# A change to a kernel

A Trainium2 kernel in Tile. Each change is traced through the code before it is run; then its result is given, and at the end why.

## The inputs

From the reference program:

~~~python
kernel_name = 'mk_prb_d2_jaxref_r4_923ec0'
~~~

The reference program's inputs, by name, type and shape:

~~~text
L0_attn_X: float32 [2, 1024, 512]
L0_attn_Wq: float32 [512, 512]
L0_attn_Wk: float32 [512, 512]
L0_attn_Wv: float32 [512, 512]
L0_attn_Wo: float32 [512, 512]
L0_ffn_w_gate: float32 [2048, 512]
L0_ffn_w_up: float32 [2048, 512]
L0_ffn_w_down: float32 [512, 2048]
L1_attn_Wq: float32 [512, 512]
L1_attn_Wk: float32 [512, 512]
L1_attn_Wv: float32 [512, 512]
L1_attn_Wo: float32 [512, 512]
L1_ffn_gate_w: float32 [1408, 512]
L1_ffn_up_w: float32 [1408, 512]
L1_ffn_down_w: float32 [512, 1408]
L1_ffn_gate_s: float32 [1408]
L1_ffn_up_s: float32 [1408]
L1_ffn_down_s: float32 [512]
~~~

## The kernel

This version passes the check below.

~~~python
from contextlib import ExitStack
import numpy as np
import concourse.bass as bass
import concourse.tile as tile
from concourse import mybir
from concourse.bass import ts
from concourse.masks import make_identity
from concourse._compat import with_exitstack
F32 = mybir.dt.float32
AF = mybir.ActivationFunctionType
ALU = mybir.AluOpType
AX = mybir.AxisListType
PSUM = bass.MemoryType.PSUM
DRAM = bass.MemoryType.DRAM
P = 128
B, T, D, H = 2, 1024, 512, 16
DH = D // H
NT = B * T
TB = 512
QC = T // P
DC = D // P
HG = P // DH
NG = H // HG
QB = 256
NQB = T // QB
SQ = 32
NSQ = QB // SQ
EPS = 1e-5
SCALE = DH ** -0.5
MASKED = -(2.0 ** 100)
HIDDEN = (2048 // P, 1408 // P)
SLICE = 2
LAG = 5
SWAP = ([d ^ 1 for d in range(DH)], [(d + DH // 2) % DH for d in range(DH)])
@with_exitstack
def two_layers(ctx: ExitStack, tc: tile.TileContext, x_in, attn_w, ffn_w, ffn_s, rope, out):
    nc = tc.nc
    ctx.enter_context(tc.manual_schedule())
    def pool(name, bufs, space=None):
        return ctx.enter_context(tc.tile_pool(name=name, bufs=bufs, **({"space": space} if space else {})))
    const = pool("const", 1)
    xp = pool("xp", 1)
    wqk_p = pool("wqk", 1)
    wv_p = pool("wv", 1)
    wo_p = pool("wo", 2)
    tab_p = pool("tab", 1)
    wgu_p = pool("wgu", 2)
    ws_p = pool("ws", 1)
    wd_p = pool("wd", 2 * SLICE)
    hp = pool("hp", 4 * SLICE)
    q_p = pool("q", 3)
    k_p = pool("k", 2)
    op = pool("op", 5)
    tp = pool("tp", 2 * (LAG + 1))
    acc_p = pool("acc", 1)
    mb_p = pool("mb", 2)
    t5_p = pool("t5", 4)
    tmp = pool("tmp", 2)
    small = pool("small", 2)
    dram = pool("dram", 4, DRAM)
    xd = pool("xd", 1, DRAM)
    p_st = pool("p_st", 2, PSUM)
    p_av = pool("p_av", 1, PSUM)
    p_x = pool("p_x", 1, PSUM)
    p_m = pool("p_m", 2, PSUM)
    ident = const.tile([P, P], F32, tag="ident", name="ident")
    make_identity(nc, ident)
    eps = const.tile([P, 1], F32, tag="eps", name="eps")
    nc.gpsimd.memset(eps, EPS)
    ones = const.tile([P, DH], F32, tag="ones", name="ones")
    nc.gpsimd.memset(ones, 1.0)
    gate_s, up_s, down_s = ffn_s
    gs = const.tile([P, gate_s.shape[1]], F32, tag="gs", name="gs")
    us = const.tile([P, up_s.shape[1]], F32, tag="us", name="us")
    ds_ = const.tile([P, D], F32, tag="ds", name="ds")
    phases = [(layer, b) for layer in range(2) for b in range(B)]
    x_mid = [xd.tile([P, D], F32, tag=f"xm{t}", name=f"xm{t}") for t in range(NT // P)]
    x, xnT, xs, oT, qT, kT, v, tables = {}, {}, {}, {}, {}, {}, {}, {}
    def source(ph, t):
        layer, b = phases[ph]
        return x_in[ts(b * QC + t, P), :] if layer == 0 else x_mid[b * QC + t]
    stats, raw_x = {}, {}
    def load_raw(ph, t):
        if ph == 0:
            raw_x[ph, t] = x[ph, t]
            return
        raw_x[ph, t] = tmp.tile([P, D], F32, tag="xs", name=f"xr{ph}_{t}")
        nc.sync.dma_start(out=raw_x[ph, t], in_=source(ph, t))
    def ln_stats(ph, t):
        tb, q = divmod(t, 4)
        if q == 0:
            stats[ph, tb] = small.tile([P, 4, 2], F32, tag="mv", name=f"mv{ph}_{tb}")
        st = small.tile([P, 6], F32, tag="st", name=f"st{ph}_{t}")
        nc.vector.bn_stats(st, raw_x.pop((ph, t)))
        nc.vector.bn_aggr(stats[ph, tb][:, q, :], st)
        if q == 3:
            rstd = small.tile([P, 4], F32, tag="rstd", name=f"rstd{ph}_{tb}")
            nc.scalar.activation(rstd, stats[ph, tb][:, :, 1], AF.Sqrt, bias=eps)
            nc.vector.reciprocal(rstd, rstd)
            stats[ph, tb] = (stats[ph, tb], rstd)
    normed = {}
    def ln_scale(ph, t):
        tb, q = divmod(t, 4)
        mv, rstd = stats[ph, tb]
        s = raw_x.pop((ph, t))
        n = tmp.tile([P, D], F32, tag="xs", name=f"xn{t}") if ph == 0 else s
        nc.vector.tensor_scalar(n, s, mv[:, q, 0:1], rstd[:, q : q + 1], ALU.subtract, ALU.mult)
        normed[ph, t] = n
    def ln_transpose(ph, t):
        tb, q = divmod(t, 4)
        if q == 0:
            xnT[ph, tb] = xp.tile([P, DC, TB], F32, tag=f"xnT{tb}", name=f"xnT{ph}_{tb}")
        s = normed.pop((ph, t))
        tr = p_m.tile([P, DC, P], F32, tag="m", name=f"tr{ph}_{t}")
        for c in range(DC):
            nc.tensor.transpose(tr[:, c, :], s[:, ts(c, P)], ident)
        nc.scalar.copy(xnT[ph, tb][:, :, ts(q, P)], tr)
        if tb == 1:
            ln_sums(ph, q)
    def ln_sums(ph, q):
        if q == 0:
            xs[ph] = [xp.tile([P, 2, TB], F32, tag=f"xs{n}", name=f"xs{n}_{ph}") for n in (1, 2, 4)]
        t1, t2, t4 = (t[:, :, ts(q, P)] for t in xs[ph])
        b11, b21 = (xnT[ph, 0][:, 2 * c : 2 * c + 2, ts(q, P)] for c in range(2))
        b12, b22 = (xnT[ph, 1][:, 2 * c : 2 * c + 2, ts(q, P)] for c in range(2))
        nc.gpsimd.tensor_tensor(t1, b12, b11, ALU.subtract)
        nc.gpsimd.tensor_tensor(t2, b22, t1, ALU.subtract)
        nc.gpsimd.tensor_tensor(t4, b21, t2, ALU.subtract)
    def ln_last_sum(ph):
        for c in range(2):
            b12, b22 = xnT[ph, 1][:, c, :], xnT[ph, 1][:, 2 + c, :]
            nc.gpsimd.tensor_tensor(b12, b22, b12, ALU.subtract)
    class Unit:
        def sums(self):
            a, b = self.weights()
            self.s12 = ws_p.tile([P, 2, 2, P], F32, tag="ws12", name=f"ws12{self.name}")
            nc.gpsimd.tensor_tensor(self.s12[:, 0], b[:, 0:2, :], b[:, 2:4, :], ALU.add)
            nc.gpsimd.tensor_tensor(self.s12[:, 1], self.s12[:, 0], a[:, 0:2, :], ALU.subtract)
        def more_sums(self):
            a, b = self.weights()
            self.s4 = ws_p.tile([P, 2, P], F32, tag="ws4", name=f"ws4{self.name}")
            nc.gpsimd.tensor_tensor(self.s4, a[:, 2:4, :], self.s12[:, 1], ALU.subtract)
            nc.gpsimd.tensor_tensor(b[:, 0:2, :], a[:, 0:2, :], b[:, 0:2, :], ALU.subtract)
        def product(self, bank, a, b, start=False):
            for c in range(2):
                nc.tensor.matmul(
                    bank,
                    a[:, c, :],
                    b[:, c, :],
                    start=(start and c == 0),
                    stop=(c == 1),
                    skip_group_check=True,
                )
        def first(self):
            self.begin()
            a, _ = self.weights()
            x0 = xnT[self.ph, 0]
            self.x = p_x.tile([P, TB], F32, tag="x", name=f"ux{self.name}")
            self.product(self.x, a[:, 0:2], x0[:, 0:2], start=True)
            one = keep(self.x, f"p1{self.name}")
            z = p_m.tile([P, TB], F32, tag="m", name=f"uz{self.name}")
            self.product(z, a[:, 2:4], x0[:, 2:4], start=True)
            self.c11(z, one)
        def second(self):
            t1, t2, _ = xs[self.ph]
            self.product(self.x, self.s12[:, 1], t2)
            self.u = keep(self.x, f"u{self.name}")
            self.y = p_m.tile([P, TB], F32, tag="m", name=f"uy{self.name}")
            self.product(self.y, self.s12[:, 0], t1, start=True)
            self.p5 = keep(self.y, f"p5{self.name}")
        def third(self, nxt):
            _, b = self.weights()
            x1 = xnT[self.ph, 1]
            self.product(self.x, b[:, 0:2], x1[:, 0:2])
            if nxt:
                nxt.sums()
            nc.vector.tensor_tensor(self.p5, self.x, self.p5, ALU.add)
            self.c22(self.p5)
            self.product(self.y, self.s4, x1[:, 2:4])
            self.c12(self.y, self.u)
        def fourth(self, nxt):
            _, b = self.weights()
            self.product(self.x, b[:, 2:4], xs[self.ph][2])
            if nxt:
                nxt.more_sums()
            self.c21(self.x)
    def keep(bank, name):
        t = t5_p.tile([P, TB], F32, tag="t5", name=name)
        nc.scalar.copy(t, bank)
        return t
    wqk = {}
    def load_wqk(ph, g, which):
        layer, _ = phases[ph]
        w = wqk_p.tile([P, DC, P], F32, tag=f"w{which}", name=f"w{which}{ph}_{g}")
        src = attn_w[layer]["qk".index(which)]
        nc.sync.dma_start(out=w, in_=src[:, ts(g, P)].rearrange("(c p) e -> p c e", p=P))
        wqk[ph, g, which] = w
    def load_next_wqk(ph, g, which):
        if (ph, g) != (len(phases) - 1, NG - 1):
            load_wqk(*((ph, g + 1) if g + 1 < NG else (ph + 1, 0)), which)
    turned = {}
    def rotated(ph, g, which, half, raw):
        layer, _ = phases[ph]
        turned[ph, g] = turned.get((ph, g), 0) + 1
        name = f"{which}{ph}_{g}_{half}"
        if which == "q":
            dst = qT[ph, g, half] = q_p.tile([P, TB], F32, tag="q", name=f"{name}T")
        else:
            if (ph, g) not in kT:
                kT[ph, g] = k_p.tile([P, T], F32, tag="k", name=f"k{ph}_{g}T")
            dst = kT[ph, g][:, ts(half, TB)]
        cos, sin = tables[ph]
        cols = ts(half, TB)
        swapped = tmp.tile([P, TB], F32, tag="swapped", name=f"sw_{name}")
        nc.vector.stream_shuffle(swapped, raw, SWAP[layer])
        nc.gpsimd.tensor_tensor(raw, raw, cos[:, cols], ALU.mult)
        nc.vector.tensor_tensor(swapped, swapped, sin[:, cols], ALU.mult)
        nc.gpsimd.tensor_tensor(dst, raw, swapped, ALU.add)
    def project_qk(ph, which, half):
        ps = p_m.tile([P, TB], F32, tag="m", name=f"ps_{which}{ph}_{half}")
        for c in range(DC):
            nc.tensor.matmul(
                ps, wqk[ph, 0, which][:, c, :], xnT[ph, half][:, c, :], start=(c == 0), stop=(c == DC - 1)
            )
        if half == 1:
            load_next_wqk(ph, 0, which)
        rotated(ph, 0, which, half, keep(ps, f"raw_{which}{ph}_{half}"))
    class QueriesKeys(Unit):
        def __init__(self, ph, g):
            self.ph, self.g, self.name = ph, g, f"_qk{ph}_{g}"
        def weights(self):
            return wqk[self.ph, self.g, "q"], wqk[self.ph, self.g, "k"]
        def begin(self):
            pass
        def c11(self, bank, one):
            nc.vector.tensor_tensor(one, bank, one, ALU.add)
            rotated(self.ph, self.g, "q", 0, one)
        def c22(self, k1):
            rotated(self.ph, self.g, "k", 1, k1)
        def c12(self, bank, u):
            nc.vector.tensor_tensor(u, bank, u, ALU.add)
            rotated(self.ph, self.g, "q", 1, u)
        def c21(self, bank):
            rotated(self.ph, self.g, "k", 0, keep(bank, f"raw{self.name}"))
            for which in "qk":
                load_next_wqk(self.ph, self.g, which)
            if self.g == NG - 1 and self.ph + 1 < len(phases):
                load_tables(self.ph + 1)
    def load_tables(ph):
        layer, b = phases[ph]
        if b > 0:
            tables[ph] = tables[ph - 1]
            return
        ts_ = []
        for n, name in enumerate(("cos", "sin")):
            t = tab_p.tile([P, T], F32, tag=name, name=f"{name}{layer}")
            nc.sync.dma_start(out=t, in_=rope[layer, n])
            ts_.append(t)
        tables[ph] = ts_
    wv = {}
    def load_wv(ph):
        layer, _ = phases[ph]
        wv[ph] = wv_p.tile([P, DC, D], F32, tag="wv", name=f"wv{ph}")
        nc.sync.dma_start(out=wv[ph], in_=attn_w[layer][2].rearrange("(c p) e -> p c e", p=P))
    def project_v(ph, t):
        x0, x1, t1 = xnT[ph, 0], xnT[ph, 1], xs[ph][0]
        cols = ts(t, P)
        def product(bank, a, c0, start):
            for c in range(2):
                nc.tensor.matmul(
                    bank,
                    a[:, c, cols],
                    wv[ph][:, c0 + c, :],
                    start=(start and c == 0),
                    stop=(c == 1),
                    skip_group_check=True,
                )
        ps1 = p_m.tile([P, D], F32, tag="m", name=f"ps_w{ph}_{t}")
        product(ps1, t1, 0, True)
        ps0 = p_m.tile([P, D], F32, tag="m", name=f"ps_v{ph}_{t}")
        product(ps0, x0[:, 0:2], 0, True)
        both = keep(ps0, f"vv{ph}_{t}")
        product(ps1, x1[:, 2:4], 2, False)
        for n in (0, 4):
            v[ph, t + n] = xp.tile([P, D], F32, tag=f"v{t + n}", name=f"v{ph}_{t + n}")
        nc.vector.tensor_tensor(v[ph, t + 4], ps1, both, ALU.add)
        product(ps0, x0[:, 2:4], 2, False)
        nc.scalar.copy(v[ph, t], ps0)
        if t == QC // 2 - 1 and ph + 1 < len(phases):
            load_wv(ph + 1)
    parts = {}
    def load_x(ph, t):
        layer, b = phases[ph]
        x[ph, t] = xp.tile([P, D], F32, tag=f"x{t}", name=f"x{ph}_{t}")
        nc.sync.dma_start(out=x[ph, t], in_=source(ph, t))
        parts[ph, t] = HIDDEN[layer] + NG
    def onto_x(ph, t, ps, n):
        layer, b = phases[ph]
        xt = x[ph, t]
        nc.vector.tensor_tensor(xt, ps, xt, ALU.add)
        parts[ph, t] -= n
        if parts[ph, t] == 0:
            row = b * QC + t
            nc.sync.dma_start(out=x_mid[row] if layer == 0 else out[ts(row, P), :], in_=xt)
            if ph + 1 < len(phases):
                fill.at(now[0] + 1, lambda: load_x(ph + 1, t))
    wo = {}
    def load_wo(ph, g):
        layer, _ = phases[ph]
        wo[ph, g] = wo_p.tile([P, D], F32, tag="wo", name=f"wo{ph}_{g}")
        nc.sync.dma_start(out=wo[ph, g], in_=attn_w[layer][3][ts(g, P), :])
    projected = {}
    def output(ph, g, t, ps, stop):
        nc.tensor.matmul(ps, oT[ph, g, t // 2][:, ts(t % 2, P)], wo[ph, g], start=True, stop=stop)
        projected[ph, g] = projected.get((ph, g), 0) + 1
        if projected[ph, g] == QC and ph * NG + g + 2 < len(phases) * NG:
            load_wo(*divmod(ph * NG + g + 2, NG))
    def output_alone(ph, g, t):
        ps = p_m.tile([P, D], F32, tag="m", name=f"ps_o{ph}_{g}_{t}")
        output(ph, g, t, ps, True)
        onto_x(ph, t, ps, 1)
    hT, wd, wgu = {}, {}, {}
    hidden_order = [(ph, k) for ph, (layer, _) in enumerate(phases) for k in range(HIDDEN[layer])]
    def load_gu(ph, k):
        layer, _ = phases[ph]
        for name, src in zip("gu", ffn_w[layer]):
            w = wgu_p.tile([P, DC, P], F32, tag=f"w{name}", name=f"w{name}{ph}_{k}")
            nc.sync.dma_start(out=w, in_=src[:, ts(k, P)].rearrange("(c p) h -> p c h", p=P))
            wgu[ph, k, name] = w
    def load_down(ph, k):
        layer, _ = phases[ph]
        n = hidden_order.index((ph, k)) + 1
        if 1 < n < len(hidden_order):
            load_gu(*hidden_order[n])
        wd[ph, k] = wd_p.tile([P, D], F32, tag="wd", name=f"wd{ph}_{k}")
        nc.sync.dma_start(out=wd[ph, k], in_=ffn_w[layer][2][ts(k, P), :])
    def hidden(ph, k, tb):
        ps = {}
        def product(name):
            ps[name] = p_m.tile([P, TB], F32, tag="m", name=f"{name}{ph}_{k}_{tb}")
            for c in range(DC):
                nc.tensor.matmul(
                    ps[name], wgu[ph, k, name][:, c, :], xnT[ph, tb][:, c, :], start=(c == 0), stop=(c == DC - 1)
                )
        def gate():
            if tb == 0:
                load_down(ph, k)
            product("g")
            hT[ph, k, tb] = hp.tile([P, TB], F32, tag="hT", name=f"hT{ph}_{k}_{tb}")
            nc.scalar.activation(hT[ph, k, tb], ps["g"], AF.Silu)
        def up():
            product("u")
            h = hT[ph, k, tb]
            nc.vector.tensor_tensor(h, ps["u"], h, ALU.mult)
        return gate, up
    class Hidden(Unit):
        def __init__(self, ph, k):
            self.ph, self.k, self.name = ph, k, f"{ph}_{k}"
        def weights(self):
            return wgu[self.ph, self.k, "g"], wgu[self.ph, self.k, "u"]
        def begin(self):
            load_down(self.ph, self.k)
            self.h = [hp.tile([P, TB], F32, tag="hT", name=f"hT{self.name}_{tb}") for tb in range(2)]
            for tb in range(2):
                hT[self.ph, self.k, tb] = self.h[tb]
        def c11(self, bank, one):
            nc.vector.tensor_tensor(self.h[0], bank, one, ALU.add)
        def c22(self, up):
            self.up = up
        def c12(self, bank, u):
            nc.vector.tensor_tensor(self.h[1], bank, u, ALU.add)
        def c21(self, bank):
            layer, _ = phases[self.ph]
            k = self.k
            if layer == 1:
                nc.gpsimd.tensor_tensor(wd[self.ph, k], wd[self.ph, k], ds_, ALU.mult)
            for h in self.h:
                nc.scalar.activation(h, h, AF.Silu, scale=1.0 if layer == 0 else gs[:, k : k + 1])
            for h, up in zip(self.h, (bank, self.up)):
                if layer == 0:
                    nc.vector.tensor_tensor(h, up, h, ALU.mult)
                else:
                    nc.vector.scalar_tensor_tensor(h, up, us[:, k : k + 1], h, ALU.mult, ALU.mult)
    def down(ph, ks, t, g):
        ps = p_m.tile([P, D], F32, tag="m", name=f"d{ph}_{ks[0]}_{t}")
        if g is not None:
            output(ph, g, t, ps, False)
        for k in ks:
            nc.tensor.matmul(
                ps,
                hT[ph, k, t // 4][:, ts(t % 4, P)],
                wd[ph, k],
                start=(g is None and k == ks[0]),
                stop=(k == ks[-1]),
            )
        onto_x(ph, t, ps, len(ks) + (g is not None))
    class Run:
        def __init__(self, ph, g, qb):
            self.ph, self.g, self.qb = ph, g, qb
            self.name = f"{ph}_{g}_{qb}"
            self.steps = qb + 1
            self.s, self.acc = {}, [None, None]
        def scores(self, n):
            q, k_ = qT[self.ph, self.g, self.qb // 2], kT[self.ph, self.g]
            q0 = self.qb % 2 * QB
            last = n == self.steps - 1
            st = [p_st.tile([P, 2, 4, P], F32, tag="st", name=f"sc{self.name}_{n}_{h2}") for h2 in range(2)]
            for k in (1, 0):
                off = 1 if last and k == 0 else 0
                for j in range(HG):
                    rows = slice(j * DH, (j + 1) * DH)
                    nc.tensor.matmul(
                        st[j // 2][:, j % 2, 2 * k + off : 2 * k + 2, :],
                        k_[rows, ts(2 * n + 1 - k, P)],
                        q[rows, q0 + off * P : q0 + QB],
                        start=True,
                        stop=True,
                    )
            if n == 0:
                self.rmax = small.tile([P, 2, NQB, 4, NSQ], F32, tag="rmax", name=f"rmax{self.name}")
            for h2 in range(2):
                s = self.s[n, h2] = tp.tile([P, 4, 2, P], F32, tag="s", name=f"s{self.name}_{n}_{h2}")
                a = 1 if last else 0
                nc.scalar.activation(
                    s[:, a:], st[h2].rearrange("p j b q -> p b j q")[:, a:], AF.Copy, scale=SCALE
                )
        def mask(self, n):
            for h2 in range(2):
                d = self.s[n, h2][:, 1:3].rearrange("p b j q -> p (b j) q")
                nc.gpsimd.affine_select(
                    out=d,
                    in_=d,
                    compare_op=ALU.is_ge,
                    fill=MASKED,
                    base=0,
                    pattern=[[0, 4], [1, P]],
                    channel_multiplier=-1,
                )
            nc.gpsimd.memset(self.rmax[:, :, n, 0, :], MASKED)
        def blocks(self, n, h2):
            a = 1 if n == self.steps - 1 else 0
            nc.vector.tensor_reduce(
                self.rmax[:, h2, n, a:].rearrange("p k b -> p (k b)"),
                self.s[n, h2][:, a:].rearrange("p k j q -> p (k j q)").rearrange("p (b s) -> p b s", s=SQ),
                AX.X,
                ALU.max,
                apply_transpose=True,
            )
            if (n, h2) == (self.steps - 1, 1):
                self.m1 = small.tile([P, 2, 2 * NSQ], F32, tag="m1", name=f"m1_{self.name}")
                nc.vector.tensor_reduce(
                    self.m1,
                    self.rmax[:, :, : self.steps].rearrange("p h n (k q) b -> p h (q b) (n k)", k=2),
                    AX.X,
                    ALU.max,
                )
        def maxima(self):
            tr = p_m.tile([HG * NSQ, P], F32, tag="m", name=f"mtr{self.name}")
            nc.tensor.transpose(tr, self.m1.rearrange("p h b -> p (h b)"), ident)
            m2 = small.tile([HG * NSQ, SQ], F32, tag="m2", name=f"m2_{self.name}")
            nc.vector.tensor_reduce(m2, tr.rearrange("c (a p) -> c p a", p=SQ), AX.X, ALU.max)
            md = dram.tile([HG * NSQ, SQ], F32, tag="md", name=f"md{self.name}")
            nc.sync.dma_start(out=md, in_=m2)
            self.mb = mb_p.tile([P, 2, 2, 2 * P], F32, tag="mb", name=f"mb{self.name}")
            nc.sync.dma_start(
                out=self.mb.rearrange("p h b q -> p (h b q)"),
                in_=md.rearrange("c s -> (c s)").partition_broadcast(P),
            )
        def exps(self, n):
            for h2 in range(2):
                s = self.s[n, h2].rearrange("p (k b) j q -> p k b (j q)", k=2)
                m = self.mb[:, h2]
                if n == self.steps - 1:
                    nc.vector.tensor_tensor(s[:, 0, 1], s[:, 0, 1], m[:, 1], ALU.subtract)
                    nc.vector.tensor_tensor(s[:, 1], s[:, 1], m, ALU.subtract)
                    e = self.s[n, h2][:, 1:]
                else:
                    m = m.rearrange("p b q -> p (b q)").unsqueeze(1).to_broadcast([P, 2, 4 * P])
                    s = s.rearrange("p k b q -> p k (b q)")
                    nc.vector.tensor_tensor(s, s, m, ALU.subtract)
                    e = self.s[n, h2]
                nc.scalar.activation(e, e, AF.Exp)
        def summed(self, n, h2):
            e = self.s[n, h2].rearrange("p (k b) j q -> p k b (j q)", k=2)
            last = n == self.steps - 1
            if n == 0:
                self.acc[h2] = acc_p.tile([P, 2, 2 * P], F32, tag=f"acc{h2}", name=f"acc{self.name}_{h2}")
            acc = self.acc[h2]
            if n == 0 and last:
                nc.gpsimd.tensor_copy(acc[:, 0], e[:, 1, 0])
                nc.gpsimd.tensor_tensor(acc[:, 1], e[:, 0, 1], e[:, 1, 1], ALU.add)
                return
            if n == 0:
                nc.gpsimd.tensor_tensor(acc, e[:, 0], e[:, 1], ALU.add)
                return
            nc.gpsimd.tensor_tensor(acc, acc, e[:, 1], ALU.add)
            if last:
                nc.gpsimd.tensor_tensor(acc[:, 1], acc[:, 1], e[:, 0, 1], ALU.add)
            else:
                nc.gpsimd.tensor_tensor(acc, acc, e[:, 0], ALU.add)
        def weighted(self, n):
            if n == 0:
                self.av = p_av.tile([P, 2, QB], F32, tag="av", name=f"av{self.name}")
            last = n == self.steps - 1
            for k in (1, 0):
                off = 1 if last and k == 0 else 0
                for j in range(HG):
                    head = self.g * HG + j
                    nc.tensor.matmul(
                        self.av[j * DH : (j + 1) * DH, 0, off * P :],
                        v[self.ph, 2 * n + 1 - k][:, ts(head, DH)],
                        self.s[n, j // 2][:, 2 * k + off : 2 * k + 2, j % 2, :],
                        start=(n == 0 and k == 1),
                        stop=(last and k == 0),
                    )
        def total(self):
            for j in range(HG):
                nc.tensor.matmul(
                    self.av[j * DH : (j + 1) * DH, 1, :],
                    ones,
                    self.acc[j // 2].rearrange("p b (j q) -> p b j q", j=2)[:, :, j % 2, :],
                    start=True,
                    stop=True,
                )
            self.s = self.acc = None
        def normalise(self):
            o = oT[self.ph, self.g, self.qb] = op.tile([P, QB], F32, tag="oT", name=f"oT{self.name}")
            sT = tmp.tile([P, NSQ, SQ], F32, tag="sT", name=f"sT{self.name}", bufs=1)
            nc.vector.transpose(sT.rearrange("p b s -> p (b s)"), self.av[:, 1, :])
            rec = small.tile([P, NSQ], F32, tag="rec", name=f"rec{self.name}")
            nc.vector.reciprocal(rec, sT[:, :, 0])
            rT = tmp.tile([P, NSQ, SQ], F32, tag="rT", name=f"rT{self.name}", bufs=1)
            nc.vector.transpose(rT, rec.unsqueeze(2).to_broadcast([P, NSQ, SQ]))
            nc.vector.tensor_tensor(
                o,
                self.av[:, 0, :],
                rT.rearrange("p b s -> p (b s)"),
                ALU.mult,
            )
    runs = [Run(ph, g, qb) for ph in range(len(phases)) for g in range(NG) for qb in range(NQB)]
    steps = [(r, n) for r in runs for n in range(r.steps)]
    per_group = NQB * (NQB + 1) // 2
    per_phase = NG * per_group
    done_at = [LAG + 1 + sum(range(1, t // 2 + 2)) for t in range(QC)]
    now = [0]
    units = {(ph, k): Hidden(ph, k) for ph, k in hidden_order}
    marks = [0]
    class Fill:
        def __init__(self):
            self.timed, self.main, self.downs, self.outs, self.qk, self.values = [], [], [], [], [], []
            self.later = 0.0
            self.turn = False
            self.held = 0
            self.unit = None
        def at(self, step, fn):
            self.timed.append((step, fn))
        def add(self, cost, fn, kind="other", unit=None, slice_=0):
            self.main.append((cost, fn, kind, unit, slice_))
        def add_unit(self, unit, slice_=0, at=None):
            items = [
                (4.0, unit.first, "first", unit, slice_),
                (4.0, unit.second, "second", unit, slice_),
                (4.0, lambda: unit.third(unit.next), "third", unit, slice_),
                (2.0, lambda: unit.fourth(unit.next), "fourth", unit, slice_),
            ]
            at = len(self.main) if at is None else at
            self.main[at:at] = items
        def left(self, end):
            n = 8.0 * len(self.values) + sum(item[0] for item in self.main) + self.later
            n += sum(len(d[2]) for d in self.downs) + 14.0 * len(self.qk)
            return n + sum(1.0 for o in self.outs if o[0] < end)
        def decide(self, step):
            if self.qk and self.qk[0][0] <= step + 1:
                n = next(i for i, item in enumerate(self.main) if item[2] == "fourth")
                self.add_unit(self.qk.pop(0)[1], at=n + 1)
            nxt = next((item[3] for item in self.main if item[2] == "first"), None)
            unit = self.unit
            unit.next = nxt if nxt else units.get((unit.ph + 1, 0))
        def new_step(self):
            if self.held == 1:
                self.held = 2
        def ready_down(self):
            return bool(self.downs) and (self.downs[0][1], self.downs[0][3]) in x
        def do_down(self, step):
            _, ph, ks, t = self.downs.pop(0)
            o = next((o for o in self.outs if o[1] == ph and o[3] == t and o[0] <= step), None)
            if o:
                self.outs.remove(o)
            down(ph, ks, t, o[2] if o else None)
            self.turn = False
            return len(ks) + (1.0 if o else 0.0)
        def do_main(self, step):
            cost, fn, kind, unit, _ = self.main.pop(0)
            if kind == "first":
                self.unit = unit
            fn()
            if kind == "second":
                self.held = 1
                self.decide(step)
            if kind == "third":
                self.held = 0
            if cost:
                self.turn = True
            return cost
        def late_output(self, step):
            for o in self.outs:
                more = any(d[1] == o[1] and d[3] == o[3] for d in self.downs) or (self.later and o[1] == self.ph)
                if o[0] <= step and (step - o[0] >= 8 or not more):
                    return o
            return None
        def do_values(self):
            self.values.pop(0)[2]()
            self.turn = False
            return 8.0
        def do_output(self, o):
            self.outs.remove(o)
            output_alone(*o[1:])
            return 1.0
        def choose(self, step):
            main = self.main[0] if self.main else None
            if self.held:
                if self.held == 1 and self.ready_down():
                    def one():
                        self.held = 2
                        return self.do_down(step)
                    return one, 2.0, False
                return (lambda: self.do_main(step)), main[0], self.held == 2
            v = self.values[0] if self.values and self.values[0][0] <= step else None
            if v and v[1] <= step:
                return self.do_values, 8.0, False
            o = self.late_output(step)
            if o:
                return (lambda: self.do_output(o)), 1.0, False
            first = main and main[2] == "first"
            full = first and self.downs and self.downs[0][0] <= main[4] - 2
            if self.ready_down() and (self.turn or full or not main):
                return (lambda: self.do_down(step)), 2.0, False
            if v and (self.turn or full or not main):
                return self.do_values, 8.0, False
            if main and not full:
                return (lambda: self.do_main(step)), main[0], False
            return None
        def run(self, step, share):
            spent = 0.0
            while True:
                n = next((i for i, item in enumerate(self.timed) if item[0] <= step), None)
                if n is not None:
                    self.timed.pop(n)[1]()
                    continue
                chosen = self.choose(step)
                if chosen is None:
                    return spent
                fn, cost, must = chosen
                if not must and spent + cost / 2 > share:
                    return spent
                spent += fn()
    fill = Fill()
    PROJ = 4.0
    slices = [0]
    def queue_phase(ph):
        layer, b = phases[ph]
        t0 = ph * per_phase
        nxt = ph + 1 if ph + 1 < len(phases) else None
        fill.ph = ph
        for g in range(NG):
            if g + 1 < NG:
                fill.qk.append((t0 + g * per_group + 1, QueriesKeys(ph, g + 1)))
            for t in range(QC):
                fill.outs.append((t0 + g * per_group + done_at[t], ph, g, t))
        fill.outs.sort()
        for t in range(QC // 2):
            fill.values.append((t0 + (4, 4, 5, 5)[t] if ph else 0, t0 + (4, 4, 6, 6)[t], lambda t=t: project_v(ph, t)))
        if nxt:
            for t in range(QC):
                fill.at(t0 + per_phase - 22 + t, lambda t=t: load_raw(nxt, t))
                fill.at(t0 + per_phase - 21 + t, lambda t=t: ln_stats(nxt, t))
        n = HIDDEN[layer]
        for k0 in range(0, n, SLICE):
            ks = list(range(k0, min(n, k0 + SLICE)))
            slices[0] += 1
            fill.later += len(ks) * QC
            for k in ks:
                if (ph, k) != (0, 0):
                    fill.add_unit(units[ph, k], slices[0])
            def queue_downs(ks=ks, s=slices[0]):
                fill.later -= len(ks) * QC
                fill.downs += [(s, ph, ks, t) for t in range(QC)]
            fill.add(0.0, queue_downs)
        if nxt is None:
            return
        def raw(t):
            if t < QC:
                load_raw(nxt, t)
        def scale(t):
            if t < QC:
                ln_scale(nxt, t)
        fill.main.insert(len(fill.main) - 2, (0.0, lambda: (raw(0), raw(1), scale(0)), "other", None, 0))
        for t in range(QC):
            def one(t=t):
                scale(t + 1)
                ln_transpose(nxt, t)
                raw(t + 2)
            fill.add(0.7, one)
        for half in range(2):
            for w in "kq":
                fill.add(PROJ, lambda w=w, half=half: project_qk(nxt, w, half))
        fill.add(0.0, lambda: (ln_last_sum(nxt), marks.append(nxt)))
    def left(ph):
        return fill.left((ph + 1) * per_phase) - (0.0 if ph + 1 == len(phases) or ph + 1 in marks else 8.0)
    for t in range(4):
        load_x(0, t)
    for w in "kq":
        load_wqk(0, 0, w)
    for t in range(4, QC):
        load_x(0, t)
    load_gu(0, 0)
    load_tables(0)
    load_wv(0)
    load_gu(0, 1)
    load_wo(0, 0)
    load_wo(0, 1)
    nc.sync.dma_start(out=gs, in_=gate_s)
    nc.sync.dma_start(out=us, in_=up_s)
    nc.sync.dma_start(out=ds_, in_=down_s.partition_broadcast(P))
    def first_stats(tb):
        for t in range(4 * tb, 4 * tb + 4):
            load_raw(0, t)
            ln_stats(0, t)
    first_stats(0)
    for tb in range(2):
        for t in range(4 * tb, 4 * tb + 4):
            load_raw(0, t)
            ln_scale(0, t)
            ln_transpose(0, t)
        if tb == 0:
            first_stats(1)
        for w in "kq":
            project_qk(0, w, tb)
        for part in hidden(0, 0, tb):
            part()
    ln_last_sum(0)
    units[0, 1].sums()
    units[0, 1].more_sums()
    total = len(steps)
    ended = None
    carried = 0.0
    for i in range(total + LAG):
        ph = min(i // per_phase, len(phases) - 1)
        now[0] = i
        fill.new_step()
        if i % per_phase == 0 and i < total:
            while ph not in marks:
                assert fill.run(i - 1, 5.0)
            queue_phase(ph)
        run, n = steps[i] if i < total else (None, 0)
        if run:
            while turned.get((ph, run.g)) != 4:
                assert fill.run(i - 1, 5.0)
            run.scores(n)
        if ended:
            ended.normalise()
            ended = None
        if 0 < i <= total and steps[i - 1][1] == steps[i - 1][0].steps - 1:
            steps[i - 1][0].maxima()
        old, m = steps[i - LAG] if i >= LAG else (None, 0)
        if run and n == run.steps - 1:
            run.mask(n)
        if old:
            old.exps(m)
            for h2 in range(2):
                old.summed(m, h2)
        end = total + LAG if ph == len(phases) - 1 else (ph + 1) * per_phase
        share = left(ph) / (end - i)
        goal = share + max(-4.0, min(4.0, carried))
        spent = fill.run(i, goal - 0.7 * share)
        if run:
            run.blocks(n, 0)
        spent += fill.run(i, goal - 0.4 * share - spent)
        if run:
            run.blocks(n, 1)
        spent += fill.run(i, goal - spent)
        carried = goal - spent
        if old:
            old.weighted(m)
            if m == old.steps - 1:
                old.total()
                ended = old
    ended.normalise()
    now[0] = total + LAG
    while fill.main or fill.downs or fill.outs:
        assert fill.run(10**6, 1e3)
def rope_tables():
    pos = np.arange(T, dtype=np.float32)
    half = np.arange(DH // 2, dtype=np.float32)
    base = np.float32(10000.0)
    freq0 = np.power(base, np.float32(-2.0) * half / np.float32(DH))
    freq1 = np.float32(1.0) / np.power(base, half / np.float32(DH // 2))
    d = np.arange(P) % DH
    tables = []
    for freq, pair, first in ((freq0, d // 2, d % 2 == 0), (freq1, d % (DH // 2), d < DH // 2)):
        angles = (freq[pair][:, None] * pos[None, :]).astype(np.float32)
        sign = np.where(first, -1.0, 1.0).astype(np.float32)[:, None]
        tables.append(np.stack([np.cos(angles), np.sin(angles) * sign]))
    return np.ascontiguousarray(np.stack(tables), dtype=np.float32)
def kernel(**inputs):
    import concourse.bacc as bacc
    from concourse.bass_utils import run_bass_kernel_spmd
    a = {k: np.asarray(v) for k, v in inputs.items()}
    arrays = {"x": a["L0_attn_X"].reshape(NT, D), "rope": rope_tables()}
    for layer in range(2):
        for w in "qkvo":
            arrays[f"w{w}{layer}"] = a[f"L{layer}_attn_W{w}"].T
    for layer, form in enumerate(("L0_ffn_w_{}", "L1_ffn_{}_w")):
        for w in ("gate", "up", "down"):
            arrays[f"{w}{layer}"] = a[form.format(w)].T
    for w in ("gate", "up"):
        arrays[f"{w}_s"] = a[f"L1_ffn_{w}_s"].reshape(-1, P).T
    arrays["down_s"] = a["L1_ffn_down_s"]
    arrays = {f"in_{k}": np.ascontiguousarray(v) for k, v in arrays.items()}
    nc = bacc.Bacc("TRN2", target_bir_lowering=False, num_devices=1, dynamic_dma_scratch_size=1024)
    given = {
        k[3:]: nc.dram_tensor(k, v.shape, mybir.dt.from_np(v.dtype), kind="ExternalInput").ap()
        for k, v in arrays.items()
    }
    out = nc.dram_tensor("out", (NT, D), F32, kind="ExternalOutput").ap()
    with tile.TileContext(nc) as tc:
        two_layers(
            tc,
            given["x"],
            [[given[f"w{w}{layer}"] for w in "qkvo"] for layer in range(2)],
            [[given[f"{w}{layer}"] for w in ("gate", "up", "down")] for layer in range(2)],
            [given["gate_s"], given["up_s"], given["down_s"]],
            given["rope"],
            out,
        )
    r = run_bass_kernel_spmd(nc, [arrays], core_ids=[0])
    return r.results[0]["out"].reshape(B, T, D)
~~~

## The check

Each version is built for the chip and then run in the instruction-level simulator with its race detector on. The run must end, and the outputs must be finite and agree with the reference within bounds. A version can fail by a data race, a semaphore race, a deadlock, NaN or inf, wrong values, a read of memory that it has not written, or a refusal by the build. The simulator fills memory that was never written with NaN and refuses most reads of bytes that still belong to an earlier tile. Tile gives a tile its slot at its first write; tiles of one tag take their slots in the order in which the code first writes them, while other ready work may be reordered; a deadlock over slots is found when the kernel is built.

## Change 1, to the kernel above

~~~diff
--- before.py
+++ after.py
@@ -394,6 +394,11 @@
                 stop=(k == ks[-1]),
             )
         onto_x(ph, t, ps, len(ks) + (g is not None))
+    waiting, rows = [], [0]
+    def spread_maxima():
+        while waiting and rows[0] < 2:
+            rows[0] += 1
+            waiting.pop(0).spread()
     class Run:
         def __init__(self, ph, g, qb):
             self.ph, self.g, self.qb = ph, g, qb
@@ -459,12 +464,14 @@
             nc.tensor.transpose(tr, self.m1.rearrange("p h b -> p (h b)"), ident)
             m2 = small.tile([HG * NSQ, SQ], F32, tag="m2", name=f"m2_{self.name}")
             nc.vector.tensor_reduce(m2, tr.rearrange("c (a p) -> c p a", p=SQ), AX.X, ALU.max)
-            md = dram.tile([HG * NSQ, SQ], F32, tag="md", name=f"md{self.name}")
-            nc.sync.dma_start(out=md, in_=m2)
+            self.md = dram.tile([HG * NSQ, SQ], F32, tag="md", name=f"md{self.name}")
+            nc.sync.dma_start(out=self.md, in_=m2)
+            waiting.append(self)
+        def spread(self):
             self.mb = mb_p.tile([P, 2, 2, 2 * P], F32, tag="mb", name=f"mb{self.name}")
             nc.sync.dma_start(
                 out=self.mb.rearrange("p h b q -> p (h b q)"),
-                in_=md.rearrange("c s -> (c s)").partition_broadcast(P),
+                in_=self.md.rearrange("c s -> (c s)").partition_broadcast(P),
             )
         def exps(self, n):
             for h2 in range(2):
@@ -480,6 +487,8 @@
                     nc.vector.tensor_tensor(s, s, m, ALU.subtract)
                     e = self.s[n, h2]
                 nc.scalar.activation(e, e, AF.Exp)
+            if n == self.steps - 1:
+                rows[0] -= 1
         def summed(self, n, h2):
             e = self.s[n, h2].rearrange("p (k b) j q -> p k b (j q)", k=2)
             last = n == self.steps - 1
@@ -575,7 +584,10 @@
                 self.add_unit(self.qk.pop(0)[1], at=n + 1)
             nxt = next((item[3] for item in self.main if item[2] == "first"), None)
             unit = self.unit
-            unit.next = nxt if nxt else units.get((unit.ph + 1, 0))
+            if nxt is None and isinstance(unit, Hidden):
+                n = hidden_order.index((unit.ph, unit.k)) + 1
+                nxt = units[hidden_order[n]] if n < len(hidden_order) else None
+            unit.next = nxt
         def new_step(self):
             if self.held == 1:
                 self.held = 2
@@ -680,7 +692,7 @@
             slices[0] += 1
             fill.later += len(ks) * QC
             for k in ks:
-                if (ph, k) != (0, 0):
+                if k > 0:
                     fill.add_unit(units[ph, k], slices[0])
             def queue_downs(ks=ks, s=slices[0]):
                 fill.later -= len(ks) * QC
@@ -701,12 +713,11 @@
                 ln_transpose(nxt, t)
                 raw(t + 2)
             fill.add(0.7, one)
-        for half in range(2):
-            for w in "kq":
-                fill.add(PROJ, lambda w=w, half=half: project_qk(nxt, w, half))
+            if t % 4 == 3:
+                for w in "kq":
+                    fill.add(PROJ, lambda w=w, half=t // 4: project_qk(nxt, w, half))
         fill.add(0.0, lambda: (ln_last_sum(nxt), marks.append(nxt)))
-    def left(ph):
-        return fill.left((ph + 1) * per_phase) - (0.0 if ph + 1 == len(phases) or ph + 1 in marks else 8.0)
+        fill.add_unit(units[nxt, 0], slices[0] + 1)
     for t in range(4):
         load_x(0, t)
     for w in "kq":
@@ -762,6 +773,7 @@
             ended = None
         if 0 < i <= total and steps[i - 1][1] == steps[i - 1][0].steps - 1:
             steps[i - 1][0].maxima()
+            spread_maxima()
         old, m = steps[i - LAG] if i >= LAG else (None, 0)
         if run and n == run.steps - 1:
             run.mask(n)
@@ -769,8 +781,9 @@
             old.exps(m)
             for h2 in range(2):
                 old.summed(m, h2)
+        spread_maxima()
         end = total + LAG if ph == len(phases) - 1 else (ph + 1) * per_phase
-        share = left(ph) / (end - i)
+        share = fill.left((ph + 1) * per_phase) / (end - i)
         goal = share + max(-4.0, min(4.0, carried))
         spent = fill.run(i, goal - 0.7 * share)
         if run:
~~~

### Trace

1. Hunks in order.
   - New `waiting, rows = [], [0]` and `spread_maxima()`, at most two broadcasts outstanding.
   - `maxima` keeps the DRAM tile as `self.md` (tag `md`) and queues the run. `spread` writes `self.mb` (tag `mb`, 2 slots).
   - `exps` lowers `rows[0]` on a run's last step.
   - `decide` falls back to the next unit of `hidden_order`.
   - `queue_phase` no longer adds `units[ph, 0]` for its own phase (`k > 0`).
   - `project_qk(nxt, w, 0)` moves between transposes 3 and 4, and half 1 follows transpose 7. `units[nxt, 0]` is queued last, and `left` goes away.
   - The main loop calls `spread_maxima()` after `maxima` and after `exps`/`summed`.

2. Names. `rows = slice(...)` in `scores` is local to that method. `exps` does `rows[0] -= 1`, a subscript store on the closure list, so no local is made. `spread` is only called after `self.md` is set in `maxima`. Nothing here is undefined.

3. Is `self.mb` always written before `exps` reads it? Runs have 1, 2, 3, 4 steps, repeating, and start at 0, 1, 3, 6, 10, 11, 13, 16, 20. Maxima fall at 1, 3, 6, 10, 11, 13, 16, 20. First exps fall at start + 5, last exps at end + 5: 5, 7, 10, 14, 15, 17, 20, 24.
   - i=1: run 0 spreads, rows 1. i=3: run 1, rows 2. i=5: run 0 ends, rows 1. i=6: run 2, rows 2. i=7: rows 1.
   - i=10: run 3 spreads, rows 2, then run 2 ends, rows 1. i=11: run 4 spreads, rows 2, and run 3's first exps comes after its spread at 10.
   - i=13: run 5 waits. i=14: run 3's last exps gives rows 1, and the second `spread_maxima()` spreads run 5. i=15: run 4 ends, rows 1. Run 5's first exps is at 16.
   - i=16: run 6 spreads, rows 2; first exps 18. i=20: run 7 spreads and run 6 ends, rows 1; first exps for run 7 is 21, and run 8 spreads at 21.
   The pattern then repeats every ten steps, and at i=total the last maxima finds rows at most 1. Every read has an earlier write.

4. Slots for `mb`. When `spread` runs, at most one other run is counted, so the two `mb` slots always have a released one in code order. At most one run waits at a time. In the former code the SP queue would have held run 5's broadcast at step 13 behind run 3's exps of step 14. Here it is issued after those exps, so no SP transfer waits on a later-coded reader.

5. Does `units[nxt, 0]` have its sums? `second` reads `s12`, and `third` reads `s4`. They are made by the preceding unit's `nxt.sums()` and `nxt.more_sums()`. When the last hidden unit of `ph` runs `decide`, `units[nxt, 0]` is already in `main` as a "first", so it becomes `unit.next`, or it follows an inserted query/key unit. Its gate/up weights were fetched in that last hidden unit's `begin` by `load_gu(*hidden_order[n])`. The sums are written before their readers.

6. What if `units[nxt, 0]` runs `decide` before `queue_phase(nxt)`? No "first" remains, so the fallback picks `units[nxt, 1]`. Its weights come from `load_down(nxt, 0)` in `begin`. Could a query/key unit slip between and overwrite `ws12`? Insertion happens only in `decide`, and the next one is in `units[nxt, 1].second`, placed after that unit's own fourth. `queue_phase(nxt)` appends k=1 first. The order matches the sums. If `queue_phase(nxt)` came first, the query/key unit is inserted before `nxt` is chosen, which is also consistent. In the last phase `n < len(hidden_order)` yields None.

7. Can the early unit read unfinished activations? It sits after `(ln_last_sum(nxt), marks.append(nxt))`, which follows transposes 0 to 7. `ln_sums` writes all of `xs` for q=0..3, and `ln_last_sum` rewrites `xnT[nxt, 1][:, 0:2]`. `project_qk(…, 1)` is queued before that rewrite, so it sees the plain values. Half 0 reads only `xnT[nxt, 0]`, complete after t=3. Dependencies on those tiles are tracked by Tile.

8. Slots for the earlier half-0 projection. The k tag has two slots: `kT[nxt, 0]` needs `kT[ph, 2]` released, whose scores end at phase step 29. The q tag has three: `qT[nxt, 0, 0]` needs `qT[ph, 2, 1]`, also step 29, and `qT[nxt, 0, 1]` needs `qT[ph, 3, 0]`, step 32. The work queued behind is about 5.6 + 16 + 14, plus remaining downs and outputs. At roughly 9 to 11 per step the tail starts near step 33 to 35, half 1 later. The k-then-q, half-0-then-half-1 order of first writes is unchanged. Stats of the next phase end near step 26, before `scale(0)`. The estimate leaves margin, though it is not an exact count.

9. `wd` (4) and `hT` (8) slots for the early unit. Its slice number is `slices[0] + 1`, which the next `queue_phase` gives the slice holding k=0 and k=1. `full` blocks its first while `downs[0][0] <= main[4] - 2`, so slice S−1 is drained and only slice S holds two `wd` and four `hT`. The downs blocking it belong to `ph`, whose `x` tiles are loaded, so `choose` can still progress and the asserts get work.

10. Weight overwrite between halves? In `project_qk`, `load_next_wqk` runs only for `half == 1`, so `wqk[nxt, 0, …]` survives half 0. Tables for `nxt` were loaded in the last query/key unit's `c21`.

11. Counting. Each `(ph, k)` is added exactly once: (0,0) by `hidden`, (1..3, 0) by the preceding phase, the rest by `k > 0`. Downs over ks=[0,1] are still queued after unit 1, so `parts` reaches zero as before. `fill.left` replacing `left` only alters pacing.

12. Forecast. No fault was found. The riskiest new access is `exps` reading a deferred `self.mb`, closed by the second `spread_maxima()` at i=14 before the read at 16. The residual doubt is the altered pacing around the k and q slots. The version is expected to pass.

Verdict before the run: it passes the check (chance of passing: 87 in 100).

### Result

The version passed the check. It also gave the right result on a Trainium2 chip.

## Why change 1 passed

A near version deadlocked:

~~~text
DeadlockException: Deadlock detected!
Tile mb2_3_1_9329 (needed by I-9330, InstDMACopy from kernel.py::465) is waiting for a slot of tag 'mb' of pool 'mb' (bufs=2); all of that tag's slots are held by mb2_2_3_9105, mb2_3_0_9203.
If the tiles on a line above must be live at the same time, raise bufs= for their tag or give some of them another tag.
  line 828, in kernel: with tile.TileContext(nc) as tc:
~~~

From that version to this one:

~~~diff
--- before.py
+++ after.py
@@ -395,4 +395,9 @@
             )
         onto_x(ph, t, ps, len(ks) + (g is not None))
+    waiting, rows = [], [0]
+    def spread_maxima():
+        while waiting and rows[0] < 2:
+            rows[0] += 1
+            waiting.pop(0).spread()
     class Run:
         def __init__(self, ph, g, qb):
@@ -460,10 +465,12 @@
             m2 = small.tile([HG * NSQ, SQ], F32, tag="m2", name=f"m2_{self.name}")
             nc.vector.tensor_reduce(m2, tr.rearrange("c (a p) -> c p a", p=SQ), AX.X, ALU.max)
-            md = dram.tile([HG * NSQ, SQ], F32, tag="md", name=f"md{self.name}")
-            nc.sync.dma_start(out=md, in_=m2)
+            self.md = dram.tile([HG * NSQ, SQ], F32, tag="md", name=f"md{self.name}")
+            nc.sync.dma_start(out=self.md, in_=m2)
+            waiting.append(self)
+        def spread(self):
             self.mb = mb_p.tile([P, 2, 2, 2 * P], F32, tag="mb", name=f"mb{self.name}")
             nc.sync.dma_start(
                 out=self.mb.rearrange("p h b q -> p (h b q)"),
-                in_=md.rearrange("c s -> (c s)").partition_broadcast(P),
+                in_=self.md.rearrange("c s -> (c s)").partition_broadcast(P),
             )
         def exps(self, n):
@@ -481,4 +488,6 @@
                     e = self.s[n, h2]
                 nc.scalar.activation(e, e, AF.Exp)
+            if n == self.steps - 1:
+                rows[0] -= 1
         def summed(self, n, h2):
             e = self.s[n, h2].rearrange("p (k b) j q -> p k b (j q)", k=2)
@@ -765,4 +774,5 @@
         if 0 < i <= total and steps[i - 1][1] == steps[i - 1][0].steps - 1:
             steps[i - 1][0].maxima()
+            spread_maxima()
         old, m = steps[i - LAG] if i >= LAG else (None, 0)
         if run and n == run.steps - 1:
@@ -772,4 +782,5 @@
             for h2 in range(2):
                 old.summed(m, h2)
+        spread_maxima()
         end = total + LAG if ph == len(phases) - 1 else (ph + 1) * per_phase
         share = fill.left((ph + 1) * per_phase) / (end - i)
~~~

The place that could break is the third broadcast in the two-slot tag `mb`. Counting steps inside a phase from 0, group 2's `qb` 3 makes its maxima at step 30, group 3's `qb` 0 at 31 and `qb` 1 at 33. The first row is last read by `exps` at step 34. In the near version `maxima` wrote the third `mb` at step 33, ahead of that reader in the code.

The message names this: `mb2_3_1_9329` waits while `mb2_2_3_9105` and `mb2_3_0_9203` hold both slots. It does not name what closes the cycle. Likely the blocked copy stopped later `nc.sync` loads, such as those of `load_raw`, and work needing them stood before the step-34 `exps`. The passing kernel has the same `maxima`; likely its pacing put no such load there.

Now `while waiting and rows[0] < 2` holds the run back, `rows[0] -= 1` marks the last read, and the second `spread_maxima()` issues the copy after it at step 34, before its first use at step 36. The deciding rule comes from the code and the message: under `tc.manual_schedule()`, a broadcast written before the last reader of the slot it takes waits on `nc.sync` for that reader, which is safe only if nothing that reader waits for stands behind the copy.

The trace in hindsight. Step 4 decided it: it places the former broadcast at step 13 ahead of the `exps` of step 14, the same place modulo ten as the message's. Its cause is the real one, though the rest of the cycle is not traced.

Step 8, "roughly 9 to 11 per step": in phase 0 the queued cost is about 476 over 40 steps, near 12. The placement of the tail there is a guess from pacing, as it says.

Step 9, "only slice S holds two `wd` and four `hT`": in phase 2 the last slice is `ks=[10]`, with one `wd` and two `hT`; the bound still holds.

The pass settles the doubt about k and q slots in step 8 for the build and this run.

To carry over. When a queued copy fills a small rotating tag, compare the step that issues it with the step of the last reader of the slot it takes, and look at what later loads on the same queue that reader waits for.
